# Pool engine's dispatch of token rows to the expert slots: a small Pool instruction placed among the indirect DMAs, with its own tile and semaphore

A Trainium2 kernel in raw Bass, reviewed for correctness before it was run.

## The reference

~~~python
import numpy as np
import jax
import jax.numpy as jnp
def _softmax(x, axis=-1):
    return jax.nn.softmax(x, axis=axis)
def _gelu(x):
    return jax.nn.gelu(x, approximate=True)
def _silu(x):
    return jax.nn.silu(x)
def _sigmoid(x):
    return jax.nn.sigmoid(x)
def _layernorm(x, axis=-1, eps=1e-05):
    m = jnp.mean(x, axis=axis, keepdims=True)
    v = jnp.var(x, axis=axis, keepdims=True)
    return (x - m) / jnp.sqrt(v + eps)
def _scatter_add(tgt, idx, src, axis=0):
    return tgt.at[idx].add(src)
def _segment_sum(src, seg, n):
    return jax.ops.segment_sum(src, seg, n)
kernel_name = 'mk_prb_d1_jaxref_r8_edb984'
def setup_inputs(seed: int=0):
    np.random.seed(seed)
    _w = jnp.asarray
    def _L0_attn_setup():
        import jax, jax.numpy as jnp
        import numpy as np
        DIM = 128
        NUM_HEADS = 16
        HEAD_DIM = DIM // NUM_HEADS
        NB_FEATURES = 32
        def _kernel_feature_map(x, proj):
            z = jnp.einsum('bhtd,hdf->bhtf', x, proj)
            return jnp.exp(z - jnp.max(z, axis=-1, keepdims=True))
        key = jax.random.key(seed)
        k1, k2, k3, k4, k5 = jax.random.split(key, 5)
        x = jax.random.normal(k1, (4, 512, DIM), dtype=jnp.float32)
        w_qkv = jax.random.normal(k2, (DIM, 3 * DIM), dtype=jnp.float32) / np.sqrt(DIM)
        w_out = jax.random.normal(k3, (DIM, DIM), dtype=jnp.float32) / np.sqrt(DIM)
        b_out = jnp.zeros((DIM,), dtype=jnp.float32)
        proj = 0.05 * jax.random.normal(k4, (NUM_HEADS, HEAD_DIM, NB_FEATURES), dtype=jnp.float32)
        return {'x': x, 'w_qkv': w_qkv, 'w_out': w_out, 'b_out': b_out, 'proj': proj}
    _L0_attn_in = _L0_attn_setup()
    def _L0_ffn_setup():
        import jax, jax.numpy as jnp
        import numpy as np
        B, T, D, E, FF, K = (4, 128, 128, 8, 256, 2)
        SINKHORN_ITERS = 3
        def _sinkhorn(log_alpha, iters=SINKHORN_ITERS):
            for _ in range(iters):
                log_alpha = log_alpha - jax.nn.logsumexp(log_alpha, axis=-1, keepdims=True)
                log_alpha = log_alpha - jax.nn.logsumexp(log_alpha, axis=-2, keepdims=True)
            gates = jnp.exp(log_alpha)
            return gates / (jnp.sum(gates, axis=-1, keepdims=True) + 1e-08)
        key = jax.random.key(seed)
        ks = jax.random.split(key, 7)
        scale = 0.02
        return {'x': jax.random.normal(ks[0], (B, T, D), dtype=jnp.float32), 'router_w': jax.random.normal(ks[1], (E, D), dtype=jnp.float32) * scale, 'router_b': jnp.zeros((E,), dtype=jnp.float32), 'temperature': jnp.ones((1,), dtype=jnp.float32) * 0.5, 'wg': jax.random.normal(ks[2], (E, D, FF), dtype=jnp.float32) * scale, 'wp': jax.random.normal(ks[3], (E, D, FF), dtype=jnp.float32) * scale, 'wo': jax.random.normal(ks[4], (E, FF, D), dtype=jnp.float32) * scale}
    _L0_ffn_in = _L0_ffn_setup()
    _d = {'L0_attn_x': _L0_attn_in['x'], 'L0_attn_w_qkv': _L0_attn_in['w_qkv'], 'L0_attn_w_out': _L0_attn_in['w_out'], 'L0_attn_b_out': _L0_attn_in['b_out'], 'L0_attn_proj': _L0_attn_in['proj'], 'L0_ffn_router_w': _L0_ffn_in['router_w'], 'L0_ffn_router_b': _L0_ffn_in['router_b'], 'L0_ffn_temperature': _L0_ffn_in['temperature'], 'L0_ffn_wg': _L0_ffn_in['wg'], 'L0_ffn_wp': _L0_ffn_in['wp'], 'L0_ffn_wo': _L0_ffn_in['wo']}
    _x0 = _d['L0_attn_x']
    _d['L0_attn_x'] = jax.random.normal(jax.random.fold_in(jax.random.key(seed), 1), (16, 256, 128), dtype=_x0.dtype)
    del _x0
    return _d
def reference(L0_attn_x, L0_attn_w_qkv, L0_attn_w_out, L0_attn_b_out, L0_attn_proj, L0_ffn_router_w, L0_ffn_router_b, L0_ffn_temperature, L0_ffn_wg, L0_ffn_wp, L0_ffn_wo):
    def _L0_attn_ref(x, w_qkv, w_out, b_out, proj):
        import jax, jax.numpy as jnp
        import numpy as np
        DIM = 128
        NUM_HEADS = 16
        HEAD_DIM = DIM // NUM_HEADS
        NB_FEATURES = 32
        def _kernel_feature_map(x, proj):
            z = jnp.einsum('bhtd,hdf->bhtf', x, proj)
            return jnp.exp(z - jnp.max(z, axis=-1, keepdims=True))
        B, T, _ = x.shape
        qkv = x @ w_qkv
        q, k, v = jnp.split(qkv, 3, axis=-1)
        def to_heads(t):
            return t.reshape(B, T, NUM_HEADS, HEAD_DIM).transpose(0, 2, 1, 3)
        q, k, v = (to_heads(q), to_heads(k), to_heads(v))
        q_prime = _kernel_feature_map(q, proj)
        k_prime = _kernel_feature_map(k, proj)
        kv = jnp.einsum('bhtf,bhtd->bhfd', k_prime, v)
        k_sum = jnp.sum(k_prime, axis=2)
        z = 1.0 / (jnp.einsum('bhtf,bhf->bht', q_prime, k_sum) + 1e-06)
        out = jnp.einsum('bhtf,bhfd,bht->bhtd', q_prime, kv, z)
        out = out.transpose(0, 2, 1, 3).reshape(B, T, DIM)
        return out @ w_out + b_out
    def _L0_ffn_ref(x, router_w, router_b, temperature, wg, wp, wo):
        import jax, jax.numpy as jnp
        import numpy as np
        B, T, D, E, FF, K = (4, 128, 128, 8, 256, 2)
        SINKHORN_ITERS = 3
        def _sinkhorn(log_alpha, iters=SINKHORN_ITERS):
            for _ in range(iters):
                log_alpha = log_alpha - jax.nn.logsumexp(log_alpha, axis=-1, keepdims=True)
                log_alpha = log_alpha - jax.nn.logsumexp(log_alpha, axis=-2, keepdims=True)
            gates = jnp.exp(log_alpha)
            return gates / (jnp.sum(gates, axis=-1, keepdims=True) + 1e-08)
        temp = jnp.maximum(temperature, 0.1)
        scores = (jnp.einsum('btd,ed->bte', x, router_w) + router_b) / temp
        gates = _sinkhorn(scores)
        topk_vals, topk_idx = jax.lax.top_k(gates, K)
        topk_gates = topk_vals / (jnp.sum(topk_vals, axis=-1, keepdims=True) + 1e-08)
        g = jax.nn.relu(jnp.einsum('btd,edf->btef', x, wg))
        p = jnp.einsum('btd,edf->btef', x, wp)
        all_out = jnp.einsum('btef,efd->bted', g * p, wo)
        gathered = jnp.take_along_axis(all_out, topk_idx[..., None], axis=2)
        expert_out = jnp.sum(gathered * topk_gates[..., None], axis=2)
        return x + expert_out
    x = L0_attn_x
    xn = _layernorm(x, axis=-1)
    x = x + _L0_attn_ref(xn, L0_attn_w_qkv, L0_attn_w_out, L0_attn_b_out, L0_attn_proj) + _L0_ffn_ref(xn, L0_ffn_router_w, L0_ffn_router_b, L0_ffn_temperature, L0_ffn_wg, L0_ffn_wp, L0_ffn_wo)
    return x
_drawn_inputs = setup_inputs
def setup_inputs(seed=0):
    import zlib
    import numpy as np
    out = dict(_drawn_inputs(seed))
    spreads = {'L0_attn_b_out': (0.0, 0.465), 'L0_ffn_router_b': (0.0, 0.8)}
    factors = {'L0_attn_proj': 64.0,
     'L0_ffn_router_w': 8.0,
     'L0_ffn_wg': 8.0,
     'L0_ffn_wp': 8.0,
     'L0_ffn_wo': 8.0,
     'L0_attn_w_qkv': 4.113,
     'L0_attn_w_out': 4.08}
    for name, (base, spread) in spreads.items():
        noise = np.random.default_rng([zlib.crc32(name.encode()), seed]).standard_normal(out[name].shape)
        drawn = base * np.exp(spread * noise) if base else spread * noise
        out[name] = jnp.asarray(drawn.astype(out[name].dtype))
    for name, factor in factors.items():
        out[name] = (out[name] * factor).astype(out[name].dtype)
    return out
~~~

## The kernel before

This version passed the check below.

Parts that the change does not touch are left out, as marked.

~~~python
from contextlib import ExitStack
import concourse.bass as bass
from concourse import mybir
F32 = mybir.dt.float32
F32R = mybir.dt.float32r
I32 = mybir.dt.int32
ALU = mybir.AluOpType
ACT = mybir.ActivationFunctionType
AX_X = mybir.AxisListType.X
P = 128
LN_EPS = 1e-5
DEN_EPS = 1e-6
GATE_EPS = 1e-8
SINKHORN_ITERS = 3
SQRT_TABLE = "sqrt_and_others"
EXP_LN_TABLE = "natural_log_exp_and_others"
def build_program(nc, x, wqT, wkT, wv, w_out, b_out, proj, router_wT, router_b, temperature, w_expert, out):
    D = wv.shape[0]
    NT = x.shape[1] // D
    NB = NT // 2
    HEADS, F = 16, proj.shape[1]
    HD = D // HEADS
    E = router_wT.shape[1]
    FF = w_expert.shape[2] // 3
    FC = FF // P
    FEAT = HEADS * F
    CH = FEAT // P
    HC = HEADS // CH
    VC = HC * HD
    AUG = VC + HC
    TOPK = 2
    ST = 256
    SLOT_TILES = (NT * P * TOPK - E) // ST + E
    LOOP = 6
    GROUP = 4
    NG = NT // GROUP
    BY_ACT = 2
    LINKS = 8
    EARLY = 13
    FLIGHT = 4
    SETTLED = 24
    YR = 16
    POOL_GROUPS = 2
    UP = 3
    DX = D + 16
    SPARE = SLOT_TILES * ST
    TOKENS = NT * P
    slots_x = nc.dram_tensor("slots_x", [SLOT_TILES * ST, DX], F32, kind="Internal").ap()
    rows_y = nc.dram_tensor("rows_y", [SLOT_TILES * ST + TOPK * TOKENS, D], F32, kind="Internal").ap()
    with ExitStack() as ctx:
        def sb(name, shape, dt=F32):
            return ctx.enter_context(nc.sbuf_tensor(name, shape, dt))
        def sem(name):
            return ctx.enter_context(nc.semaphore(name))
        ident = sb("ident", [P, P])
        ones = sb("ones", [P, P])
        earlier = sb("earlier", [P, P])
        earlier_r, ones_r = sb("earlier_r", [P, P], F32R), sb("ones_r", [P, P], F32R)
        head_of_row = sb("head_of_row", [P, HEADS])
        chunk_mask = sb("chunk_mask", [P, AUG])
        rank_of_expert = sb("rank_of_expert", [P, E])
        tile_number = sb("tile_number", [P, SLOT_TILES, E])
        scan_keep = sb("scan_keep", [P, E, NT])
        spare_row = sb("spare_row", [P, 2 * SLOT_TILES])
        eps_tile = sb("eps_tile", [P, 1])
        acc = sb("acc", [P, NT, D])
        xn = sb("xn", [P, NT, DX])
        v_aug = sb("v_aug", [P, NT, CH * AUG])
        wqT_sb, wkT_sb, wv_sb, w_out_sb = (sb(n, [P, D]) for n in ("wqT_sb", "wkT_sb", "wv_sb", "w_out_sb"))
        b_out_sb = sb("b_out_sb", [P, D])
        proj_sb = sb("proj_sb", [P, F])
        proj_diag = sb("proj_diag", [P, HEADS, F])
        w_feat_high, w_feat_low = (sb(n, [P, 2, FEAT], F32R) for n in ("w_feat_high", "w_feat_low"))
        xnT_high, xnT_low = (sb(n, [P, NT * P], F32R) for n in ("xnT_high", "xnT_low"))
        router_sb = sb("router_sb", [P, E])
        router_b_sb = sb("router_b_sb", [P, E])
        temp_sb = sb("temp_sb", [P, 1])
        temp_lim = sb("temp_lim", [P, 1])
        inv_temp = sb("inv_temp", [P, 1])
        stats = sb("stats", [P, NT, 6])
        moments = sb("moments", [P, NT, 2])
        std = sb("std", [P, NT])
        rstd = sb("rstd", [P, NT])
        shift = sb("shift", [P, NT])
        base_scale = sb("base_scale", [P, NT])
        neg_max = [sb(f"neg_max{n}", [P, HEADS]) for n in range(4)]
        z_sb = [sb(f"z_sb{n}", [P, FEAT]) for n in range(4)]
        feat = [[sb(f"feat{i}_{n}", [P, FEAT]) for n in range(4)] for i in range(2)]
        kv_sb = [sb(f"kv_sb{i}", [P, CH, AUG]) for i in range(2)]
        qT_sb = [sb(f"qT_sb{h}", [P, CH * P]) for h in range(2)]
        den = sb("den", [P, 2 * CH, HC])
        inv_den = sb("inv_den", [P, 2 * CH, HC])
        att = sb("att", [P, 2 * P])
        attT = sb("attT", [P, 2 * P])
        W = NT * E
        scores = sb("scores", [P, W])
        row_max, row_sum, row_ln = (sb(n, [P, NT]) for n in ("row_max", "row_sum", "row_ln"))
        row_shift, row_exp, row_log = (sb(n, [P, W]) for n in ("row_shift", "row_exp", "row_log"))
        col_negmax, col_sum, col_ln = (sb(n, [P, 1]) for n in ("col_negmax", "col_sum", "col_ln"))
        col_exp, col_log = (sb(n, [P, 2 * P]) for n in ("col_exp", "col_log"))
        gate_exp = sb("gate_exp", [P, W])
        gate_sum, gate_inv, best_rank = (sb(n, [P, NT]) for n in ("gate_sum", "gate_inv", "best_rank"))
        top = [sb(f"top{k}", [P, NT]) for k in range(TOPK)]
        chosen = [sb(f"chosen{k}", [P, W]) for k in range(TOPK)]
        ranked = sb("ranked", [P, W])
        mask = sb("mask", [P, W], F32R)
        top_sum, top_inv = sb("top_sum", [P, NT]), sb("top_inv", [P, NT])
        second_weight = sb("second_weight", [P, NT])
        prefix, start = (sb(n, [P, E, NT]) for n in ("prefix", "start"))
        position, picked = sb("position", [P, W]), [sb(f"picked{k}", [P, W]) for k in range(TOPK)]
        padded_i, whole_i = sb("padded_i", [P, E], I32), sb("whole_i", [P, E], I32)
        end_slot, first_slot = (sb(n, [P, E]) for n in ("end_slot", "first_slot"))
        slot_f = [sb(f"slot_f{k}", [P, NT]) for k in range(TOPK)]
        slot_i = [sb(f"slot_i{k}", [P, NT], I32) for k in range(TOPK)]
        expert_f = sb("expert_f", [P, SLOT_TILES])
        expert_i = sb("expert_i", [P, SLOT_TILES], I32)
        w_tile = sb("w_tile", [P, LOOP, 3 * FF])
        zeros = w_tile[:, 0, 0:2 * DX]
        x_tile = [sb(f"x_tile{i}", [P, 2, DX]) for i in range(LOOP)]
        w_high = [sb(f"w_high{i}", [P, 2 * FF], F32R) for i in range(UP)]
        w_low = [sb(f"w_low{i}", [P, 2 * FF], F32R) for i in range(UP)]
        xT_high = [sb(f"xT_high{i}", [P, ST], F32R) for i in range(UP)]
        xT_low = [sb(f"xT_low{i}", [P, ST], F32R) for i in range(UP)]
        gate_act = [sb(f"gate_act{i}", [P, FC * ST]) for i in range(2)]
        rest, is_best = gate_act[1][:, 0:W], gate_act[1][:, W:2 * W]
        past = gate_act[0][:, 0:SLOT_TILES * E].rearrange("p (t e) -> p t e", e=E)
        hidden = [sb(f"hidden{i}", [P, FC, ST]) for i in range(UP)]
        row_i = sb("row_i", [P, SLOT_TILES, 2], I32)
        bank = [ctx.enter_context(nc.psum_tensor(f"bank{i}", [P, 512], F32)) for i in range(8)]
        V_BANK, Z_BANK, QT_BANK, KV_BANK, ROUTE_BANK = 0, 1, 5, 6, 7
        XT_BANK, UP_BANK, Y_BANK = 0, 2, 6
        ND = CH * AUG
        x_landed = [sem(f"x_landed{g}") for g in range(NG)]
        feature_weights_landed, weights_landed, zeros_landed = (
            sem(n) for n in ("feature_weights_landed", "weights_landed", "zeros_landed"))
        zeros_set, consts_set, ident_set, chunk_mask_set = (
            sem(n) for n in ("zeros_set", "consts_set", "ident_set", "chunk_mask_set"))
        head_set, proj_landed = sem("head_set"), sem("proj_landed")
        stats_done, moments_done, std_done, rstd_done, shift_done = (
            sem(n) for n in ("stats_done", "moments_done", "std_done", "rstd_done", "shift_done"))
        xn_by_pool, xn_by_act = sem("xn_by_pool"), sem("xn_by_act")
        xnT_ready, xnT_copied, scores_ready, base_added = (
            sem(n) for n in ("xnT_ready", "xnT_copied", "scores_ready", "base_added"))
        diag_ready, w_feat_ready, w_feat_copied = sem("diag_ready"), sem("w_feat_ready"), sem("w_feat_copied")
        w_feat_split, xnT_rounded, xnT_split = sem("w_feat_split"), sem("xnT_rounded"), sem("xnT_split")
        z_ready, z_negmax, z_shifted, feat_ready = (
            sem(n) for n in ("z_ready", "z_negmax", "z_shifted", "feat_ready"))
        v_ready, v_copied, ones_set, kv_ready, kv_masked = (
            sem(n) for n in ("v_ready", "v_copied", "ones_set", "kv_ready", "kv_masked"))
        base_scaled = sem("base_scaled")
        qT_ready, qT_copied, nd_ready, den_step, att_ready = (
            sem(n) for n in ("qT_ready", "qT_copied", "nd_ready", "den_step", "att_ready"))
        attT_ready, attT_copied, proj_ready, acc_added = (
            sem(n) for n in ("attT_ready", "attT_copied", "proj_ready", "acc_added"))
        route_step = sem("route_step")
        row_shifted, row_exped, row_summed, row_lned, row_normed = (
            sem(n) for n in ("row_shifted", "row_exped", "row_summed", "row_lned", "row_normed"))
        cols_in, col_maxed, col_summed, col_lned, col_normed, rows_in = (
            sem(n) for n in ("cols_in", "col_maxed", "col_summed", "col_lned", "col_normed", "rows_in"))
        gates_summed = sem("gates_summed")
        gate_half, gate_quarter = sb("gate_half", [P, W // 2]), sb("gate_quarter", [P, W // 4])
        gates_exped, mask_ready, counts_ready, slots_ready, experts_ready = (
            sem(n) for n in ("gates_exped", "mask_ready", "counts_ready", "slots_ready", "experts_ready"))
        scattered = [sem(f"scattered{i}") for i in range(FLIGHT)]
        w_landed = [sem(f"w_landed{i}") for i in range(LOOP)]
        rows_landed = [sem(f"rows_landed{i}") for i in range(LOOP)]
        y_sent = [sem(f"y_sent{i}") for i in range(YR)]
        shares_step, gates_inverted, top_inverted = sem("shares_step"), sem("gates_inverted"), sem("top_inverted")
        meta_set, weights_set, bias_added = sem("meta_set"), sem("weights_set"), sem("bias_added")
        w_high_ready, w_low_ready, xT_high_ready, xT_low_ready = (
            sem(n) for n in ("w_high_ready", "w_low_ready", "xT_high_ready", "xT_low_ready"))
        xT_ready, up_ready, relu_done, hidden_ready, y_ready, y_scaled, rows_numbered = (
            sem(n) for n in ("xT_ready", "up_ready", "relu_done", "hidden_ready", "y_ready", "y_scaled", "rows_numbered"))
        plane_landed = [[sem(f"plane{k}_landed{g}") for g in range(NG)] for k in range(TOPK)]
        added_by_pool, added_by_dve = sem("added_by_pool"), sem("added_by_dve")
        out_stored = sem("out_stored")
        N_FEATURE_WEIGHTS, N_WEIGHTS = 3, 5
        def routing_tile(j):
            return (j % 2) * NB + j // 2
        def by_tile(t):
            return t[:, :].rearrange("p (i e) -> p i e", e=E)
        def by_expert(t):
            return t[:, :].rearrange("p (e i) -> p i e", e=E)
        def wide(t, n):
            return t[:, :].unsqueeze(2).broadcast_to([P, t.shape[1], n])
        def over_tiles(t, n):
            return t[:, :].unsqueeze(1).broadcast_to([P, n, t.shape[1]])
        def xnT(j):
            return v_aug[:, j, 0:P]
        def xnT_group(g):
            return v_aug[:, g * GROUP:(g + 1) * GROUP, 0:P]
        def v_group(g):
            return v_aug[:, g * GROUP:(g + 1) * GROUP, :].rearrange("p j (c a) -> p (j c) a", a=AUG)
        def by_token_tile(t):
            return t.rearrange("p (j d) -> p j d", d=P)
        def v_bank(g):
            return bank[(KV_BANK, V_BANK)[g % 2]]
        def qT_bank(h, route):
            return QT_BANK if h == 0 or route else ROUTE_BANK
        def late(v, n):
            return not isinstance(v, int) or v >= n
        def attend_early(engine, step, ahead_of_last=None):
            step(-1, -1, 1, back=False, tail=False, route=True)
            step(0, 0, 0, tail=False, route=True)
            for b in range(1, EARLY):
                if b == EARLY - 1 and ahead_of_last:
                    ahead_of_last()
                step(b, b // 2, b % 2)
        def attend_late(step):
            for b in range(EARLY, NB + 1):
                step(b, b // 2, b % 2, front=b + 1 < NB, back=b < NB)
        def ahead(n, q, r):
            return LOOP * q + r + n, q + (r + n) // LOOP, (r + n) % LOOP
        def xT_bank(r):
            return bank[XT_BANK + r % 2][:, 0:ST]
        def up_bank(half, r):
            return bank[UP_BANK + 2 * half + r % 2]
        def y_bank(r, t):
            return bank[Y_BANK + r % 2][:, t * D:(t + 1) * D]
        def y_tile(r, t):
            return xn[:, 2 * (r % YR) + t, 0:D]
        def y_plane(k, g):
            whole = (xn, w_tile)[k][:, :, :].rearrange("p j d -> p (j d)")
            return whole[:, g * GROUP * D:(g + 1) * GROUP * D]
        def in_token_order(t, col):
            return t[:, :, col].rearrange("p (n two) -> p two n", two=2)
        def in_routing_order(t):
            return t[:, :].rearrange("p (two n) -> p two n", two=2)
        def store_group(engine, g, added, before):
            engine.wait_ge(added, TOPK * (before + 1))
            cols = slice(g * GROUP * D, (g + 1) * GROUP * D)
            engine.dma_start(out[:, cols], acc[:, g * GROUP:(g + 1) * GROUP, :].rearrange("p j d -> p (j d)"))\
                .then_inc(out_stored, 16)
        def combine(engine, k, g, added, before):
            engine.wait_ge(plane_landed[k][g], 16)
            if k == 1:
                engine.wait_ge(added, TOPK * before + 1)
            tiles = acc[:, g * GROUP:(g + 1) * GROUP, :].rearrange("p j d -> p (j d)")
            engine.tensor_tensor(tiles, y_plane(k, g), tiles, ALU.add).then_inc(added, 1)
        def exists(k):
            return not isinstance(k, int) or k < SLOT_TILES
        def experts(engine, step):
            for k in range(LOOP):
                step(k // LOOP, k % LOOP)
            last = (SLOT_TILES - LOOP + 1) // LOOP
            with engine.Fori(1, last) as q:
                for r in range(LOOP):
                    step(q, r)
            for k in range(LOOP * last, SLOT_TILES):
                step(k // LOOP, k % LOOP)
        block = ctx.enter_context(nc.Block())
        @block.sync
        def _(sp):
            for g in range(NG):
                cols = slice(g * GROUP * D, (g + 1) * GROUP * D)
                sp.dma_start(acc[:, g * GROUP:(g + 1) * GROUP, :].rearrange("p j d -> p (j d)"),
                             x[:, cols]).then_inc(x_landed[g], 16)
            for dst, src in ((wv_sb[:, :], wv), (w_out_sb[:, :], w_out), (b_out_sb[:, :], b_out.broadcast_to([P, D])),
                             (router_b_sb[:, :], router_b.broadcast_to([P, E])),
                             (temp_sb[:, :], temperature.broadcast_to([P, 1]))):
                sp.dma_start(dst, src).then_inc(weights_landed, 16)
            sp.wait_ge(zeros_set, 1)
            ZR = ST * SLOT_TILES // P
            for r in range(0, ZR, 2):
                rows = slots_x.rearrange("(p r) d -> p (r d)", p=P)
                sp.dma_start(rows[:, r * DX:(r + 2) * DX], zeros).then_inc(zeros_landed, 16)
            expert_reg = sp.alloc_register("expert_reg")
            xs = slots_x.rearrange("(k p t) d -> k p (t d)", t=2, p=P)
            def load_rows(k, q, r):
                if late(k, LOOP):
                    sp.wait_ge(y_scaled, k - LOOP + 1)
                    sp.wait_ge(rows_numbered, k - LOOP + 1)
                sp.dma_start(x_tile[r][:, :, :].rearrange("p t d -> p (t d)"),
                             xs[bass.ds(k, 1), :, :].rearrange("a p n -> (a p) n"))\
                    .then_inc(rows_landed[r], 16)
            def load_weights(k, q, r):
                sp.reg_load(expert_reg, expert_i[0:1, bass.ds(k, 1)])
                e = bass.ds(sp.snap(expert_reg, min_val=0, max_val=E - 1), 1)
                if late(k, LOOP):
                    sp.wait_ge(y_ready, k - LOOP + 1)
                sp.dma_start(w_tile[:, r, :], w_expert[e, :, :].rearrange("a p n -> (a p) n"))\
                    .then_inc(w_landed[r], 16)
            def expert_step(q, r):
                weights, rows = ahead(LOOP - 1, q, r), ahead(LOOP - 1, q, r)
                if exists(weights[0]) and late(weights[0], LOOP):
                    load_weights(*weights)
                if exists(rows[0]) and late(rows[0], LOOP):
                    load_rows(*rows)
            sp.wait_ge(zeros_landed, 16 * (ST * SLOT_TILES // P // 2))
# ... lines 290 to 298 left out
                r = (SLOT_TILES + n) % YR
                sp.wait_ge(y_sent[r], 2 * 16 * len(range(r, SLOT_TILES, YR)))
            planes = rows_y[SPARE:SPARE + TOPK * TOKENS, :].rearrange("(k p j) d -> k p (j d)", k=TOPK, p=P)
            for g in range(NG):
                for k in range(TOPK):
                    sp.dma_start(y_plane(k, g), planes[k, :, g * GROUP * D:(g + 1) * GROUP * D])\
                        .then_inc(plane_landed[k][g], 16)
            for g in range(POOL_GROUPS):
                store_group(sp, g, added_by_pool, g)
            sp.wait_ge(out_stored, 16 * (NG + 1))
        @block.gpsimd
        def _(pool):
            def row_after(k, first, end):
                pool.iota(xn[:, first:end, D], pattern=[[1, end - first]], base=SPARE + k * TOKENS + first,
                          channel_multiplier=NT, allow_small_or_imprecise_dtypes=True).then_inc(meta_set, 1)
            def second_choice(first, end, part):
                for i in range(FLIGHT):
                    pool.wait_ge(scattered[i], 16 * (end // FLIGHT))
                row_after(1, first, end)
                halves = slice(first // 2, end // 2)
                pool.tensor_copy(in_token_order(xn, D + 1)[:, :, halves], in_routing_order(second_weight)[:, :, halves])\
                    .then_inc(meta_set, 1)
                pool.wait_ge(meta_set, 3 + 2 * part)
            pool.memset(head_of_row[:, :], 1.0).then_inc(head_set, 1)
            pool.memset(eps_tile[:, :], LN_EPS).then_inc(consts_set, 1)
            pool.memset(ones[:, :], 1.0).then_inc(consts_set, 1)
            pool.wait_ge(head_set, 1)
            pool.affine_select(out=head_of_row[:, :], in_=head_of_row[:, :], compare_op=ALU.is_ge, fill=0.0, base=0,
                               pattern=[[-HD, HEADS]], channel_multiplier=1).then_inc(head_set, 1)
            pool.memset(zeros, 0.0).then_inc(zeros_set, 1)
            pool.wait_ge(head_set, 2)
            pool.affine_select(out=head_of_row[:, :], in_=head_of_row[:, :], compare_op=ALU.is_ge, fill=0.0,
                               base=HD - 1, pattern=[[HD, HEADS]], channel_multiplier=-1).then_inc(head_set, 1)
            pool.memset(ident[:, :], 0.0).then_inc(zeros_set, 1)
            pool.memset(xn[:, :, D:DX], 0.0).then_inc(zeros_set, 1)
            pool.memset(earlier[:, :], 1.0).then_inc(zeros_set, 1)
            pool.memset(scan_keep[:, :, :], 1.0).then_inc(zeros_set, 1)
            pool.wait_ge(zeros_set, 5)
            pool.affine_select(out=ident[:, :], in_=ident[:, :], compare_op=ALU.not_equal, fill=1.0, base=0,
                               pattern=[[-1, P]], channel_multiplier=1).then_inc(ident_set, 1)
            pool.affine_select(out=earlier[:, :], in_=earlier[:, :], compare_op=ALU.is_ge, fill=0.0, base=-1,
                               pattern=[[1, P]], channel_multiplier=-1).then_inc(consts_set, 1)
            pool.wait_ge(consts_set, 3)
            pool.tensor_copy(earlier_r[:, :], earlier[:, :]).then_inc(consts_set, 1)
            pool.tensor_copy(ones_r[:, :], ones[:, :]).then_inc(consts_set, 1)
            row_after(0, 0, NT)
            pool.iota(spare_row[:, :], pattern=[[ST, SLOT_TILES], [1, 2]], base=0, channel_multiplier=2,
                      allow_small_or_imprecise_dtypes=True).then_inc(consts_set, 1)
            pool.memset(scan_keep[:, :, 0:1], 0.0).then_inc(consts_set, 1)
            pool.iota(rank_of_expert[:, :], pattern=[[-1, E]], base=E, channel_multiplier=0,
                      allow_small_or_imprecise_dtypes=True).then_inc(consts_set, 1)
            pool.iota(tile_number[:, :, :], pattern=[[ST, SLOT_TILES], [0, E]], base=0, channel_multiplier=0,
                      allow_small_or_imprecise_dtypes=True).then_inc(consts_set, 1)
            for g in range(NG):
                pool.wait_ge(rstd_done, g + 1)
                for t in range(GROUP - BY_ACT):
                    j = g * GROUP + t
                    ins = pool.tensor_scalar(xn[:, j, 0:D], acc[:, j, :], moments[:, j, 0:1], rstd[:, j:j + 1],
                                             ALU.subtract, ALU.mult)
                ins.then_inc(xn_by_pool, 1)
            for g in range(NG):
                cols = slice(g * GROUP * P, (g + 1) * GROUP * P)
                pool.wait_ge(xnT_copied, g + 1)
                pool.tensor_copy(by_token_tile(xnT_high[:, cols]), xnT_group(g)).then_inc(xnT_rounded, 1)
                pool.wait_ge(xnT_rounded, g + 1)
                pool.tensor_tensor(by_token_tile(xnT_low[:, cols]), xnT_group(g), by_token_tile(xnT_high[:, cols].bitcast(F32)),
                                   ALU.subtract)\
                    .then_inc(xnT_split, 1)
            def set_ones(g):
                pool.wait_ge(v_ready, g + 1)
                pool.wait_ge(xnT_split, g + 1)
                pool.memset(v_group(g)[:, :, VC:AUG], 1.0).then_inc(ones_set, 1)
            def half_tile(n):
                return n // 2, slice(n % 2 * D // 2, (n % 2 + 1) * D // 2)
            def add_bias(n):
                j, cols = half_tile((n + 4 * (EARLY - 1)) % (2 * NT))
                pool.tensor_tensor(acc[:, j, cols], acc[:, j, cols], b_out_sb[:, cols], ALU.add).then_inc(bias_added, 1)
            pool.wait_ge(weights_landed, 16 * N_WEIGHTS)
            pool.wait_ge(xn_by_pool, NG)
            pool.wait_ge(xn_by_act, NG)
            for g in range(NG - 2):
                set_ones(g)
            pool.wait_ge(gates_exped, 1)
            parts = by_tile(gate_exp)
            for n in range(3):
                half, to = E >> (n + 1), (gate_half, gate_quarter, gate_sum)[n]
                if n >= 1:
                    pool.wait_ge(gates_summed, n)
                to = to[:, :].rearrange("p (i e) -> p i e", e=half)
                pool.tensor_tensor(to, parts[:, :, 0:half], parts[:, :, half:2 * half], ALU.add).then_inc(gates_summed, 1)
                parts = to
            pool.wait_ge(gates_summed, 3)
            pool.tensor_scalar(gate_sum[:, :], gate_sum[:, :], GATE_EPS, None, ALU.add).then_inc(gates_summed, 1)
            for g in range(NG - 2, NG):
                set_ones(g)
            pool.wait_ge(gates_inverted, 1)
            pool.wait_ge(meta_set, 1)
            for k in range(TOPK):
                pool.tensor_tensor(top[k][:, :], top[k][:, :], gate_inv[:, :], ALU.mult).then_inc(shares_step, 1)
            pool.wait_ge(shares_step, TOPK)
            pool.tensor_scalar(top_sum[:, :], top[0][:, :], GATE_EPS, None, ALU.add).then_inc(shares_step, 1)
            pool.wait_ge(shares_step, TOPK + 1)
            pool.tensor_tensor(top_sum[:, :], top_sum[:, :], top[1][:, :], ALU.add).then_inc(shares_step, 1)
            pool.wait_ge(top_inverted, 1)
            pool.tensor_tensor(in_token_order(xn, D + 1), in_routing_order(top[0]), in_routing_order(top_inv), ALU.mult)\
                .then_inc(weights_set, 1)
            pool.tensor_tensor(second_weight[:, :], top[1][:, :], top_inv[:, :], ALU.mult).then_inc(weights_set, 1)
            pool.wait_ge(zeros_landed, 16 * (ST * SLOT_TILES // P // 2))
            pool.wait_ge(weights_set, TOPK)
            for k in range(TOPK):
                pool.wait_ge(slots_ready, k + 1)
                for j in range(NT):
                    i = routing_tile(j)
                    n = k * NT + j
                    if k == 1 and j == 0:
                        second_choice(0, SETTLED, 0)
                    if k == 1 and j == SETTLED:
                        second_choice(SETTLED, NT, 1)
                    if n >= FLIGHT:
                        pool.wait_ge(scattered[n % FLIGHT], 16 * (n // FLIGHT))
                    pool.indirect_dma_start(slots_x, bass.IndirectOffsetOnAxis(slot_i[k][:, i:i + 1], 0),
                                            xn[:, j, :], None).then_inc(scattered[n % FLIGHT], 16)
            spent = [t[:, :] for t in (scores, row_shift, row_exp, row_log, col_exp, col_log, gate_exp, ranked, position,
                                       *picked, *chosen)] + [scan_keep[:, :, :].rearrange("p e i -> p (e i)")]
            CLOSE = 2 * SLOT_TILES - YR
            def gaps_up_to(n):
                return n if n < CLOSE else CLOSE + (n - CLOSE) // 2
            GAPS = gaps_up_to(2 * SLOT_TILES)
            def fill_gap(n):
                piece = n * 2 * NT // GAPS
                if (n + 1) * 2 * NT // GAPS > piece:
                    add_bias(piece)
                else:
                    pool.memset(spent[n - piece], 0.0)
            def send_rows(k):
                pool.wait_ge(rows_numbered, k + 1)
                pool.wait_ge(y_scaled, k + 1)
                for t in range(2):
                    pool.indirect_dma_start(rows_y, bass.IndirectOffsetOnAxis(row_i[:, k, t:t + 1], 0), y_tile(k, t), None)\
                        .then_inc(y_sent[k % YR], 16)
                    if gaps_up_to(2 * k + t + 1) > gaps_up_to(2 * k + t):
                        fill_gap(gaps_up_to(2 * k + t))
            pool.wait_ge(base_added, NT)
            pool.wait_ge(acc_added, EARLY - 1)
            for k in range(SLOT_TILES):
                send_rows(k)
            pool.wait_ge(bias_added, 2 * NT)
            pool.wait_ge(acc_added, GROUP // 2 * POOL_GROUPS)
            for g in range(POOL_GROUPS):
                for k in range(TOPK):
                    combine(pool, k, g, added_by_pool, g)
        CONSTS = 9
        @block.tensor
        def _(pe):
            def feature_weights():
                pe.wait_ge(diag_ready, 1)
                diag = proj_diag[:, :, :].rearrange("p h f -> p (h f)")
                pe.matmul(bank[2][:, :], wkT_sb[:, :], diag, start=True, stop=True).then_inc(w_feat_ready, 1)
                pe.matmul(bank[3][:, :], wqT_sb[:, :], diag, start=True, stop=True).then_inc(w_feat_ready, 1)
            def keep_warm(n, free_bank):
                for _ in range(n):
                    pe.matmul(bank[free_bank][:, 0:P], ones[:, :], ones[:, :], start=True, stop=True)
            def transposes(g):
                if g >= 2:
                    pe.wait_ge(xnT_copied, g - 1)
                pe.wait_ge(xn_by_pool, g + 1)
                pe.wait_ge(xn_by_act, g + 1)
                for t in range(GROUP):
                    mm = pe.transpose(bank[g % 2][:, t * P:(t + 1) * P], xn[:, g * GROUP + t, 0:D], ident[:, :])
                mm.then_inc(xnT_ready, 1)
            def router(g):
                pe.wait_ge(xnT_copied, g + 1)
                for t in range(GROUP):
                    j = g * GROUP + t
                    i = routing_tile(j)
                    mm = pe.matmul(bank[ROUTE_BANK][:, i * E:(i + 1) * E], xnT(j),
                                   router_sb[:, :], start=True, stop=True)
                mm.then_inc(scores_ready, 1)
            pe.wait_ge(consts_set, 2)
            keep_warm(8, 4)
            pe.wait_ge(feature_weights_landed, 16 * N_FEATURE_WEIGHTS)
            feature_weights()
            pe.wait_ge(ident_set, 1)
            for g in range(NG):
                keep_warm(2, 4)
                transposes(g)
                if g >= 1:
                    router(g - 1)
            def xT(t, f, half):
                return t[:, (2 * f + half) * P:(2 * f + half + 1) * P]
            def z(n, f):
                if n == 0:
                    pe.wait_ge(xnT_split, f // 2 + 1)
                if late(f, 1):
                    pe.wait_ge(z_shifted, 4 * f + n - 3)
                to, half, qk = bank[Z_BANK + n][:, :], n % 2, n // 2
                pe.matmul(to, xT(xnT_high, f, half), w_feat_high[:, qk, :], start=True, stop=False)
                pe.matmul(to, xT(xnT_high, f, half), w_feat_low[:, qk, :], start=False, stop=False)
                pe.matmul(to, xT(xnT_low, f, half), w_feat_high[:, qk, :], start=False, stop=True).then_inc(z_ready, 1)
            def values(g):
                if g == 0:
                    pe.wait_ge(weights_landed, 16 * N_WEIGHTS)
                if g >= 2:
                    pe.wait_ge(v_copied, g - 1)
                for t in range(GROUP):
                    mm = pe.matmul(v_bank(g)[:, t * P:(t + 1) * P], xnT(g * GROUP + t), wv_sb[:, :], start=True, stop=True)
                mm.then_inc(v_ready, 1)
            def kv(b, par):
                pe.wait_ge(feat_ready, 4 * b + 2)
                pe.wait_ge(v_copied, NG - 1 if b == 0 else NG)
                pe.wait_ge(ones_set, b // 2 + 1)
                if late(b, 1):
                    pe.wait_ge(att_ready, b)
                if isinstance(b, int) and b == EARLY:
                    pe.wait_ge(y_scaled, SLOT_TILES)
                for c in range(CH):
                    for h in range(2):
                        mm = pe.matmul(bank[KV_BANK][:, c * AUG:(c + 1) * AUG], feat[par][h][:, c * P:(c + 1) * P],
                                       v_aug[:, 2 * b + h, c * AUG:(c + 1) * AUG], start=(h == 0), stop=(h == 1))
                mm.then_inc(kv_ready, 1)
            def qT(h, b, par, route):
                pe.wait_ge(feat_ready, 4 * b + 3 + h)
                if h == 1 and route:
                    pe.wait_ge(qT_copied, 2 * b + 1)
                elif h == 1:
                    pe.wait_ge(slots_ready, TOPK)
                    pe.wait_ge(qT_copied, 2 * b)
                elif late(b, 2):
                    pe.wait_ge(acc_added, b - 1)
                for c in range(CH):
                    mm = pe.transpose(bank[qT_bank(h, route)][:, c * P:(c + 1) * P],
                                      feat[par][2 + h][:, c * P:(c + 1) * P], ident[:, :])
                mm.then_inc(qT_ready, 1)
            def numden(b, par):
                pe.wait_ge(qT_copied, 2 * b + 2)
                pe.wait_ge(kv_masked, b + 1)
                for h in range(2):
                    for c in range(CH):
                        at = ND + (h * CH + c) * AUG
                        mm = pe.matmul(bank[KV_BANK][:, at:at + AUG], qT_sb[h][:, c * P:(c + 1) * P],
                                       kv_sb[par][:, c, :], start=True, stop=True)
# ... lines 540 to 1126 left out
def kernel(L0_attn_x, L0_attn_w_qkv, L0_attn_w_out, L0_attn_b_out, L0_attn_proj, L0_ffn_router_w, L0_ffn_router_b,
# ... lines 1128 to 1132 left out
    B, T, D = x.shape
    NT = B * T // P
    w_qkv = np.asarray(L0_attn_w_qkv)
    wg, wp, wo = (np.asarray(a) for a in (L0_ffn_wg, L0_ffn_wp, L0_ffn_wo))
    E, _, FF = wg.shape
# ... lines 1138 to 1153 left out
    args = [nc.dram_tensor(n, a.shape, mybir.dt.from_np(a.dtype), kind="ExternalInput").ap() for n, a in arrays.items()]
    out = nc.dram_tensor("out_dram", (P, NT * D), F32, kind="ExternalOutput").ap()
# ... lines 1156 to 1160 left out
~~~

## The change

The scatter loop on the Pool queue issues 64 indirect DMAs almost back to back, whereas the later `send_rows` loop already places small Pool instructions between its indirect DMAs. The change gives the scatter loop the same shape: a one-column memset of a scratch tile `tick` goes ahead of each indirect DMA, and its completion is counted on a new semaphore `ticked`. No data of the kernel passes through `tick`, so the results are meant to stay as they were while the DMAs are paced differently.

~~~diff
--- before.py
+++ after.py
@@ -62,8 +62,9 @@
         tile_number = sb("tile_number", [P, SLOT_TILES, E])
         scan_keep = sb("scan_keep", [P, E, NT])
         spare_row = sb("spare_row", [P, 2 * SLOT_TILES])
         eps_tile = sb("eps_tile", [P, 1])
+        tick = sb("tick", [P, 1])
         acc = sb("acc", [P, NT, D])
         xn = sb("xn", [P, NT, DX])
         v_aug = sb("v_aug", [P, NT, CH * AUG])
         wqT_sb, wkT_sb, wv_sb, w_out_sb = (sb(n, [P, D]) for n in ("wqT_sb", "wkT_sb", "wv_sb", "w_out_sb"))
@@ -165,8 +166,9 @@
         w_landed = [sem(f"w_landed{i}") for i in range(LOOP)]
         rows_landed = [sem(f"rows_landed{i}") for i in range(LOOP)]
         y_sent = [sem(f"y_sent{i}") for i in range(YR)]
         shares_step, gates_inverted, top_inverted = sem("shares_step"), sem("gates_inverted"), sem("top_inverted")
+        ticked = sem("ticked")
         meta_set, weights_set, bias_added = sem("meta_set"), sem("weights_set"), sem("bias_added")
         w_high_ready, w_low_ready, xT_high_ready, xT_low_ready = (
             sem(n) for n in ("w_high_ready", "w_low_ready", "xT_high_ready", "xT_low_ready"))
         xT_ready, up_ready, relu_done, hidden_ready, y_ready, y_scaled, rows_numbered = (
@@ -415,8 +417,9 @@
                     if k == 1 and j == SETTLED:
                         second_choice(SETTLED, NT, 1)
                     if n >= FLIGHT:
                         pool.wait_ge(scattered[n % FLIGHT], 16 * (n // FLIGHT))
+                    pool.memset(tick[:, :], 0.0).then_inc(ticked, 1)
                     pool.indirect_dma_start(slots_x, bass.IndirectOffsetOnAxis(slot_i[k][:, i:i + 1], 0),
                                             xn[:, j, :], None).then_inc(scattered[n % FLIGHT], 16)
             spent = [t[:, :] for t in (scores, row_shift, row_exp, row_log, col_exp, col_log, gate_exp, ranked, position,
                                        *picked, *chosen)] + [scan_keep[:, :, :].rearrange("p e i -> p (e i)")]
~~~

## The check

The check is the build for the chip, then a run in the instruction-level simulator with its race detector on. The run must end, and the outputs must be finite and agree with the reference within bounds. The ways it can end:

A. it passes
B. a data race: two accesses to the same memory (SBUF, PSUM or DRAM) that nothing orders, a PSUM bank conflict among them
C. a semaphore race: a wait that different increments can meet, or an increment or clear that is not ordered with a wait and can change what the wait sees
D. deadlock or hang: instructions wait on each other for ever, whether the build finds the cycle, the simulator stops, or the run times out
E. NaN or inf turns up in an output or on the way
F. wrong values: finite, but they differ from the reference by more than the check allows
G. a read of memory that was never written or still holds another tile's data, or an access out of bounds
H. the build refuses the kernel: no space, an operand or instruction that the hardware rules do not allow, or a check of the builder such as low-precision accumulation
I. the chip stops the program with an error

## The review, before the run

**The scratch tile `tick` (least trusted).** The only writer is `pool.memset(tick[:, :], 0.0).then_inc(ticked, 1)`, and nothing reads the tile. The loop runs TOPK * NT = 2 * 32 = 64 times, so the same 4 bytes per partition are written 64 times.

What orders one write with the next has to be found.
- `ticked` climbs to 64, but no `wait_ge(ticked, …)` exists in the change.
- For n = 0..3 the guard `if n >= FLIGHT` is false, so between memsets 0 and 1, 1 and 2, and 2 and 3 the Pool queue holds only an indirect DMA. No wait separates them.
- From n = 4 the wait is on `scattered[n % FLIGHT]`, the completion of DMA n-4. It covers at best memset n-4, and never memset n-1.
- `second_choice` waits on `scattered` and `meta_set`, never on `ticked`.

Only Pool program order is left. The Trainium skill's GPSIMD Engine Reference says that completion gates whatever waits on an instruction's semaphore and does not hold back the next Pool instruction. On silicon each core rewrites its own partitions with the same 0.0, so the value cannot be wrong. A race detector that asks for a semaphore between two overlapping writes will still report the pair.

**How the rest of the Pool code treats this.** In the code shown, every overlapping pair of Pool accesses has a self-wait.
- `affine_select` on `head_of_row` follows `pool.wait_ge(head_set, 1)` and then `pool.wait_ge(head_set, 2)`.
- The second write of `scan_keep` comes after `pool.wait_ge(zeros_set, 5)`.
- `set_ones` waits on Pool's own `xnT_split` before it overwrites columns that Pool has only read.
- `combine` waits on its own `added` before its second add.

The closest relative is `fill_gap`. SLOT_TILES = 8184 // 256 + 8 = 39 and GAPS = 62 + 8 = 70, with 64 bias pieces, so six filler memsets remain. They go to `spent[n - piece]`, whose index rises by one at each memset, so no buffer is written twice. One scratch buffer would have been simpler if repeated unordered writes were accepted.

The evidence the other way is `keep_warm`, which rewrites one PSUM region with no wait and passes. That is TensorE, whose matmuls complete in order, so it does not settle the question for Pool.

**Semaphore `ticked`.** One engine increments it and nobody waits, so no wait can be met by the wrong increment and nothing can block. By count the kernel goes from 139 to 140 named semaphores, against the 256 on the core, of which some are reserved.

**Scatter itself.** The `scattered` waits and increments are unchanged. Each of the four gets 16 increments of 16, and `second_choice(0, 24, 0)` and `second_choice(24, 32, 1)` still ask for 16 * 6 and 16 * 8. The memset touches neither `xn` nor `slot_i`, so the DMA sources are safe.

**Deadlock.** The memset carries no wait and depends on nothing, so no cycle is added.

**SBUF space.** The declarations shown add up to about 53,045 words, or 212,180 bytes per partition, against roughly 212,992 usable. Rounding each tensor to 32 bytes gives about 212,416. `tick` needs 4 bytes, or 32 if padded, so it should fit. The margin is small, and coarser padding or hidden allocations could use it up.

**Values, NaN, uninitialised reads.** `tick` is never read and 0.0 is finite. A memset of an SBUF [P, 1] fp32 tile on Pool is the form already used for `eps_tile`, so operand rules hold.

**Other engines.** `tick` is its own allocation with no alias, unlike `zeros` or `rest`, so no cross-engine access can overlap it.

The outcome turns on whether the detector accepts Pool program order for overlapping writes. The self-waits and the distinct `spent` buffers say that it does not.

Chances: A 0.28, B 0.62, C 0.02, D 0.01, E 0.005, F 0.01, G 0.005, H 0.04, I 0.01.

Forecast: B

## The result

The version failed with a data race.

~~~text
RaceCondition: Single-core race (core 0)
WRITE(tick) without proper synchronization with prior op WRITE(tick) which is Pool instruction #75, but this WRITE is only synchronized with Pool instructions through #74.
Prior Instruction I-591 :  PL Memset wait:S[slots_ready]>=1 out=[dt.float32@tick_set:[[1, 128], [1, 1]]] mode=Const constant=0  update:S[ticked]++1
Current Instruction I-595 :  PL Memset out=[dt.float32@tick_set:[[1, 128], [1, 1]]] mode=Const constant=0  update:S[ticked]++1
~~~

## The repair

A later version passed the same check. Against the failing version:

~~~diff
--- before.py
+++ after.py
@@ -57,19 +57,18 @@
         earlier = sb("earlier", [P, P])
         earlier_r, ones_r = sb("earlier_r", [P, P], F32R), sb("ones_r", [P, P], F32R)
         head_of_row = sb("head_of_row", [P, HEADS])
         chunk_mask = sb("chunk_mask", [P, AUG])
         rank_of_expert = sb("rank_of_expert", [P, E])
         tile_number = sb("tile_number", [P, SLOT_TILES, E])
         scan_keep = sb("scan_keep", [P, E, NT])
         spare_row = sb("spare_row", [P, 2 * SLOT_TILES])
         eps_tile = sb("eps_tile", [P, 1])
-        tick = sb("tick", [P, 1])
         acc = sb("acc", [P, NT, D])
         xn = sb("xn", [P, NT, DX])
         v_aug = sb("v_aug", [P, NT, CH * AUG])
         wqT_sb, wkT_sb, wv_sb, w_out_sb = (sb(n, [P, D]) for n in ("wqT_sb", "wkT_sb", "wv_sb", "w_out_sb"))
         b_out_sb = sb("b_out_sb", [P, D])
         proj_sb = sb("proj_sb", [P, F])
         proj_diag = sb("proj_diag", [P, HEADS, F])
         w_feat_high, w_feat_low = (sb(n, [P, 2, FEAT], F32R) for n in ("w_feat_high", "w_feat_low"))
         xnT_high, xnT_low = (sb(n, [P, NT * P], F32R) for n in ("xnT_high", "xnT_low"))
@@ -412,19 +411,19 @@
                 for j in range(NT):
                     i = routing_tile(j)
                     n = k * NT + j
                     if k == 1 and j == 0:
                         second_choice(0, SETTLED, 0)
                     if k == 1 and j == SETTLED:
                         second_choice(SETTLED, NT, 1)
                     if n >= FLIGHT:
                         pool.wait_ge(scattered[n % FLIGHT], 16 * (n // FLIGHT))
-                    pool.memset(tick[:, :], 0.0).then_inc(ticked, 1)
+                    pool.memset(ranked[:, n:n + 1], 0.0).then_inc(ticked, 1)
                     pool.indirect_dma_start(slots_x, bass.IndirectOffsetOnAxis(slot_i[k][:, i:i + 1], 0),
                                             xn[:, j, :], None).then_inc(scattered[n % FLIGHT], 16)
             spent = [t[:, :] for t in (scores, row_shift, row_exp, row_log, col_exp, col_log, gate_exp, ranked, position,
                                        *picked, *chosen)] + [scan_keep[:, :, :].rearrange("p e i -> p (e i)")]
             CLOSE = 2 * SLOT_TILES - YR
             def gaps_up_to(n):
                 return n if n < CLOSE else CLOSE + (n - CLOSE) // 2
             GAPS = gaps_up_to(2 * SLOT_TILES)
             def fill_gap(n):
~~~

## Which parts matter

Each of these was run through the same check:

- only the part of the repair at lines 421 to 421 (from `pool.memset(tick[:, :], 0.0).then_inc(ticked, 1)`) of the failing version: passed the check

## Why

**The fault.** The added line `pool.memset(tick[:, :], 0.0).then_inc(ticked, 1)` stands in a loop that runs TOPK * NT = 2 * 32 = 64 times. Every trip writes the same column of `tick`. Each write increments `ticked`, but no wait on `ticked` was added. An increment orders nothing until something waits for it.

**How the message comes about.** The prior instruction, I-591, carries `wait:S[slots_ready]>=1`. That is `pool.wait_ge(slots_ready, k + 1)` with k = 0, and the first Pool instruction after it is the memset of n = 0. The guard `if n >= FLIGHT` with FLIGHT = 4 is false for n = 0 to 3, so no wait stands between the memset of n = 0 and that of n = 1. I-595 is printed without a wait. It must be n = 1, because a later trip would have come after the n = 0 and n = 1 pair had already been refused.

The tool counts the first memset as Pool instruction #75. It says the second write is synchronized only through #74. Every Pool instruction before the first memset is therefore covered, and that memset is not. Program order on the Pool queue does not count as ordering between two overlapping writes.

The tool printed only this pair. By the code, most later trips have the same gap. For n = 1 to 3 there is no wait at all. From n = 4 the loop waits on `scattered[n % FLIGHT]`, the completion of DMA n - 4, which says nothing of memset n - 1. Trips n = 32 and n = 56 differ: `second_choice` ends there with a wait on `meta_set` for Pool instructions issued after memset n - 1, which by the tool's way of counting ("through #74") should cover that memset too. No run shows these later pairs as reports.

**The repair.** The line that matters is `pool.memset(ranked[:, n:n + 1], 0.0).then_inc(ticked, 1)`. Since n = k * NT + j runs from 0 to 63, each memset has its own column, and `ranked` is W = NT * E = 256 columns wide. No two of these writes share a byte, so nothing needs ordering between them. This removes the overlap and does not merely hide it from the check. A run with only this line of the repair passed.

Deleting `tick = sb("tick", [P, 1])` is tidying. `ticked` stays, still without a waiter.

The choice of `ranked` brings its own duty: the routing code must be done with it before the scatter begins. Its uses there are left out above. The passing runs show that the detector found that ordering sufficient and that the values held. `ranked` is also entry 7 of `spent`, but `fill_gap` has GAPS - 2 * NT = 70 - 64 = 6 filler memsets, which reach entries 0 to 5 only.

Keeping `tick` and adding `pool.wait_ge(ticked, n)` before the memset for n >= 1 should also order the writes. This was not run, and it would put a further wait into a loop meant to be paced.

**Not settled.** No run shows whether the extra memsets improve the pacing of the DMAs. The message does not name the wait that had covered Pool instructions up to #74; by the code, `pool.wait_ge(weights_set, TOPK)` waits for the last two Pool computations before the loop and is the likely one.

## On a chip

Most likely only the checker objects: every write stores 0.0, nothing reads `tick`, and by the Trainium skill's GPSIMD Engine Reference each Pool core works on its own 16 partitions of every instruction. This rests on that page and on the code; no run on a chip is shown.

## The review in hindsight

The review forecast B and named the pair that the tool reported: "between memsets 0 and 1, 1 and 2, and 2 and 3 the Pool queue holds only an indirect DMA."

Two steps decided it. The first was looking for a wait to match the increment and finding that "no `wait_ge(ticked, …)` exists in the change". The second was reading the rest of the Pool code as evidence of what the detector demands. `pool.wait_ge(head_set, 1)` between two passes over `head_of_row`, and `fill_gap` taking a fresh buffer for each memset, both suggest that Pool program order is not accepted.

It also weighed `keep_warm`, which rewrites one PSUM region without a wait and passes, and set it aside because that is TensorE. The result agrees with that distinction, at least for Pool.

No flaw that touches the forecast shows; "Only Pool program order is left" does not allow for the `meta_set` waits before n = 32 and n = 56. The 0.28 left for A reflects an open question about the detector that the code alone could not close. The repair follows the `fill_gap` pattern the review had pointed to: a different place for each memset.

## What to carry to other kernels

When a change adds a scratch write inside a loop, ask what orders trip n + 1's write after trip n's, even if one engine does both and nobody reads the result. A `then_inc` with no matching wait orders nothing, and this race detector does not accept Pool program order for overlapping writes. Where the value does not matter, giving each trip its own bytes of an SBUF tile, in another column of the same partitions, removes the need for a wait between the trips. If those bytes come from an older buffer, check that its last read and write are ordered before the loop, and that any later use of it is ordered after.
